# A change to a kernel

A Trainium2 kernel in Tile. Each change is traced through the code before it is run; then its result is given, and at the end why.

## The kernel

This version passes the check below. Lines that stand in the diff are not repeated here, as marked.

~~~python
# ... lines 1 to 4 stand in the diff
from concourse import mybir
from concourse.bass import ts
from concourse.masks import make_identity
from concourse._compat import with_exitstack
F32 = mybir.dt.float32
U32 = mybir.dt.uint32
I32 = mybir.dt.int32
AF = mybir.ActivationFunctionType
ALU = mybir.AluOpType
AX = mybir.AxisListType
PSUM = bass.MemoryType.PSUM
P = 128
THETA = 10000.0
SCALE_BASE = 64
NEG = -1.0e30
LOWEST = -3.0e38
@with_exitstack
def kernel_body(
    ctx: ExitStack,
    tc: tile.TileContext,
    x: bass.AP,
    w_q: bass.AP,
    w_k: bass.AP,
    w_v: bass.AP,
    w_o: bass.AP,
    gate_w: bass.AP,
    w_gate_up: bass.AP,
    w_down: bass.AP,
    sh_gate_up: bass.AP,
    sh_down: bass.AP,
    rope: bass.AP,
    out: bass.AP,
):
    nc = tc.nc
    B, S, D = x.shape
    HD = rope.shape[1]
    NH = w_q.shape[1] // HD
    NKV = w_k.shape[1] // HD
    GRP = NH // NKV
    E = gate_w.shape[0]
    I = w_down.shape[1]
    SI = sh_down.shape[0]
    K = 2
    assert HD == P and S % P == 0 and S <= 512 and D % P == 0
    NC = D // P
    NQ = S // P
# ... lines 51 to 95 stand in the diff
    wo = wat.tile([P, NH, D], F32, name="wo")
# ... lines 97 to 115 stand in the diff
        out=mask, in_=mask, compare_op=ALU.is_ge, fill=NEG,
        base=S - P, pattern=[[-1, S]], channel_multiplier=1,
    )
    zero = const.tile([P, D], F32, name="zero")
    nc.gpsimd.memset(zero, 0.0)
# ... lines 121 to 126 stand in the diff
    nc.gpsimd.affine_select(
        out=before, in_=before, compare_op=ALU.is_gt, fill=0.0,
        base=0, pattern=[[1, P]], channel_multiplier=-1,
    )
    ones = const.tile([P, P], F32, name="ones")
    nc.gpsimd.memset(ones, 1.0)
    steps = const.tile([P, NT], F32, name="steps")
    nc.gpsimd.iota(
        steps, pattern=[[P, NT]], base=0, channel_multiplier=0,
        allow_small_or_imprecise_dtypes=True,
    )
    iota_b = const.tile([1, NB], F32, name="iota_b")
    nc.gpsimd.iota(
# ... lines 140 to 165 stand in the diff
            out=upto, in_=upto, compare_op=ALU.is_ge, fill=0.0,
            base=0, pattern=[[1, E], [-1, E]], channel_multiplier=0,
        )
        gwT = rt.tile([P, NC, E], F32, name="gwT")
        tp = ps_tr.tile([P, S], F32, name="tp")
# ... lines 171 to 183 stand in the diff
        sc = rt.tile(full, F32, name="r_sc")
        nc.vector.tensor_tensor(
# ... lines 186 to 202 stand in the diff
        pick = [rt.tile(full, F32, name=f"r_p{k}") for k in range(K)]
        for k in range(K):
            nc.vector.tensor_copy(wts[:, k, :], m8[:, :, k])
            nc.vector.tensor_tensor(
                pick[k], ie, idx[:, :, k : k + 1].to_broadcast(full), ALU.is_equal
# ... lines 208 to 213 stand in the diff
            nxt = rt.tile(full, F32, name=f"r_run{shift}")
# ... lines 215 to 225 stand in the diff
            cmp, cnt[:, 1, :].unsqueeze(2).to_broadcast(sq),
            steps.unsqueeze(1).to_broadcast(sq), ALU.is_gt,
        )
        nb = rt.tile([P, E], F32, name="r_nb")
        nc.vector.tensor_reduce(nb, cmp, AX.X, ALU.add)
        cum = rt.tile([P, E, E], F32, name="r_cum")
        nc.vector.tensor_tensor(
            cum, nb.unsqueeze(1).to_broadcast([P, E, E]), upto, ALU.mult
# ... lines 234 to 239 stand in the diff
            base, base, float(P), cnt[:, 0, :], ALU.mult, ALU.add
        )
        pos = rt.tile(full, F32, name="r_pos")
        nc.vector.tensor_sub(pos, run, both)
# ... lines 244 to 254 stand in the diff
            le, iota_b.unsqueeze(2).to_broadcast(wide),
            end[0:1, :].unsqueeze(1).to_broadcast(wide), ALU.is_ge,
        )
        ex = rt.tile([1, NB], F32, name="r_ex")
# ... lines 259 to 368 stand in the diff
            v_sb[b] = w2.tile([P, NQ, NKV * HD], F32, name="v_sb")
        pv = ps_pr.tile([P, NKV * HD], F32, name="pr")
        for c in range(NC):
            nc.tensor.matmul(
                pv, xnT[:, c, ts(b * NQ + t, P)], wv[:, c, :],
                start=(c == 0), stop=(c == NC - 1),
            )
        nc.scalar.copy(v_sb[b][:, t, :], pv)
    def rotated(b, w, h, cs, sn, name, bufs):
        pr = ps_pr.tile([P, S], F32, name="pr")
        for c in range(NC):
            nc.tensor.matmul(
                pr, w[:, c, ts(h, HD)], xnT[:, c, ts(b, S)],
                start=(c == 0), stop=(c == NC - 1),
            )
        hh = HD // 2
        r = w2.tile([P, S], F32, name=name, bufs=bufs)
        t2 = w2.tile([P, S], F32, name="rot2")
# ... lines 387 to 422 stand in the diff
            nc.scalar.activation(
                pi, pi, AF.Exp, bias=nm[:, i : i + 1], scale=SCALE,
# ... lines 425 to 514 stand in the diff
    "L0_ffn_shared_gate_up", "L0_ffn_shared_down",
]
def _rope_tables(seq, head_dim):
    import numpy as np
    f = np.float32
    half = head_dim // 2
    inv_freq = f(1.0) / (f(THETA) ** (np.arange(half, dtype=f) / f(half)))
    pos = np.arange(seq, dtype=f)
    freqs = np.outer(pos, inv_freq).astype(f)
    freqs = np.concatenate([freqs, freqs], axis=-1)
    cos, sin = np.cos(freqs), np.sin(freqs)
    sin[:, :half] *= -1
    s = (pos + f(SCALE_BASE / 2.0)) / f(SCALE_BASE)
    s = np.broadcast_to(s[:, None], (seq, half))
    xs = np.stack([s, f(1.0) / s], axis=-1).reshape(seq, head_dim)
    kx = f(1.0) / xs
    tables = np.stack([cos * xs, sin * xs, cos * kx, sin * kx])
    return np.ascontiguousarray(tables.transpose(0, 2, 1)).astype(f)
def kernel(**inputs):
    import numpy as _np
    import concourse.bacc as _bacc
    import concourse.tile as _tile
    from concourse import mybir as _mybir
    from concourse.bass_utils import run_bass_kernel_spmd as _run
    nc = _bacc.Bacc("TRN2", target_bir_lowering=False, num_devices=1)
    arrays, args = {}, []
    def given(name, a):
        arrays[name] = a
        args.append(
            nc.dram_tensor(name, a.shape, _mybir.dt.from_np(a.dtype), kind="ExternalInput").ap()
        )
    for name in _INS:
        given(f"in_{name}_dram", _np.ascontiguousarray(inputs[name]))
    shape = inputs["L0_attn_x"].shape
    given("rope_dram", _rope_tables(shape[1], P))
    args.append(nc.dram_tensor("out_0_dram", shape, F32, kind="ExternalOutput").ap())
    with _tile.TileContext(nc) as tc:
        kernel_body(tc, *args)
    r = _run(nc, [arrays], core_ids=[0])
    return r.results[0]["out_0_dram"]
~~~

## The check

Each version is built for the chip and then run in the instruction-level simulator with its race detector on. The run must end, and the outputs must be finite and agree with the reference within bounds. A version can fail by a data race, a semaphore race, a deadlock, NaN or inf, wrong values, a read of memory that it has not written, or a refusal by the build. The simulator fills memory that was never written with NaN and refuses most reads of bytes that still belong to an earlier tile. Tile gives a tile its slot at its first write; tiles of one tag take their slots in the order in which the code first writes them, while other ready work may be reordered; a deadlock over slots is found when the kernel is built.

## Change 1, to the kernel above

~~~diff
--- before.py
+++ after.py
@@ -1,4 +1,5 @@
 import math
+from collections import defaultdict
 from contextlib import ExitStack
 import concourse.bass as bass
 import concourse.tile as tile
@@ -51,45 +52,35 @@
     NT = B * NQ
     SCALE = 1.0 / math.sqrt(HD)
     NB = NT * K + E - 1
-    IC = I // 2
-    assert I % 2 == 0 and IC <= P
+    IB = P // 2
+    IA = I - IB
+    assert IB < I and IA <= P
     NS = -(-SI // P)
     SC = -(-SI // NS)
     xf = x.flatten_outer_dims().rearrange("(n p) d -> p n d", p=P)
     of = out.flatten_outer_dims().rearrange("(n p) d -> p n d", p=P)
     xs_d = tc.dram_tile([NB * P, D], F32, name="xs_d")
     ys_d = tc.dram_tile([NB * P, D], F32, name="ys_d")
+    s_d = tc.dram_tile([(B - 1) * S, D], F32, name="s_d")
+    sf_d = s_d.rearrange("(n p) d -> p n d", p=P)
     const = ctx.enter_context(tc.tile_pool(name="const", bufs=1))
     keep = ctx.enter_context(tc.tile_pool(name="keep", bufs=1))
     small = ctx.enter_context(tc.tile_pool(name="small", bufs=3))
     wat = ctx.enter_context(tc.tile_pool(name="wat", bufs=1))
     w2 = ctx.enter_context(tc.tile_pool(name="w2", bufs=2))
-    ps_pr = ctx.enter_context(tc.tile_pool(name="ps_pr", bufs=1, space=PSUM))
+    ps_pr = ctx.enter_context(tc.tile_pool(name="ps_pr", bufs=2, space=PSUM))
     ps_sc = ctx.enter_context(tc.tile_pool(name="ps_sc", bufs=2, space=PSUM))
     ps_tr = ctx.enter_context(tc.tile_pool(name="ps_tr", bufs=2, space=PSUM))
     ps_o = ctx.enter_context(tc.tile_pool(name="ps_o", bufs=1, space=PSUM))
     ps_s = ctx.enter_context(tc.tile_pool(name="ps_s", bufs=1, space=PSUM))
     xn = keep.tile([P, NT, D], F32, name="xn")
     xnT = keep.tile([P, NC, NT * P], F32, name="xnT")
-    s_sb = keep.tile([P, NT - NQ, D], F32, name="s_sb")
+    s_sb = keep.tile([P, NQ, D], F32, name="s_sb")
     mv = keep.tile([P, NT, 2], F32, name="mv")
     rstd = keep.tile([P, NT], F32, name="rstd")
     wts = keep.tile([P, K, NT], F32, name="wts")
     slot = keep.tile([P, K, NT], U32, name="slot")
     blk = keep.tile([1, NB], I32, name="blk")
-    for b in range(B):
-        nc.sync.dma_start(xn[:, ts(b, NQ), :], xf[:, ts(b, NQ), :])
-    ident = const.tile([P, P], F32, name="ident")
-    make_identity(nc, ident)
-    eps_t = const.tile([P, 1], F32, name="eps_t")
-    nc.gpsimd.memset(eps_t, 1e-5)
-    iota_e = const.tile([P, E], F32, name="iota_e")
-    nc.gpsimd.iota(
-        iota_e, pattern=[[1, E]], base=0, channel_multiplier=0,
-        allow_small_or_imprecise_dtypes=True,
-    )
-    gw = const.tile([E, D], F32, name="gw")
-    nc.scalar.dma_start(gw, gate_w)
     wk = wat.tile([P, NC, NKV * HD], F32, name="wk")
     wv = wat.tile([P, NC, NKV * HD], F32, name="wv")
     wq = wat.tile([P, NC, NH * HD], F32, name="wq")
@@ -97,19 +88,27 @@
     rp = wat.tile([P, 4, S], F32, name="rp")
     sgu = wat.tile([P, NC, 2 * SI], F32, name="sgu")
     sd = wat.tile([P, NS, D], F32, name="sd")
-    nc.scalar.dma_start(wv, w_v.rearrange("(c p) n -> p c n", p=P))
-    nc.scalar.dma_start(wk, w_k.rearrange("(c p) n -> p c n", p=P))
-    nc.scalar.dma_start(rp, rope.rearrange("k p s -> p k s"))
-    for q in range(NKV):
+    gw = const.tile([E, D], F32, name="gw")
+    def load_wq(q):
         nc.sync.dma_start(
             wq[:, :, ts(q, GRP * HD)],
             w_q[:, ts(q, GRP * HD)].rearrange("(c p) n -> p c n", p=P),
         )
+    for n in range(NQ):
+        (nc.sync, nc.scalar)[n % 2].dma_start(xn[:, n, :], xf[:, n, :])
+    nc.scalar.dma_start(wk, w_k.rearrange("(c p) n -> p c n", p=P))
+    load_wq(0)
+    nc.scalar.dma_start(rp[:, 2:], rope[2:].rearrange("k p s -> p k s"))
+    nc.sync.dma_start(rp[:, :2], rope[:2].rearrange("k p s -> p k s"))
+    nc.scalar.dma_start(wv, w_v.rearrange("(c p) n -> p c n", p=P))
+    for b in range(1, B):
+        nc.sync.dma_start(xn[:, ts(b, NQ), :], xf[:, ts(b, NQ), :])
+    for q in range(1, NKV):
+        load_wq(q)
+    nc.sync.dma_start(gw, gate_w)
     nc.sync.dma_start(wo, w_o.rearrange("(h p) n -> p h n", p=P))
-    nc.sync.dma_start(sgu, sh_gate_up.rearrange("(c p) j -> p c j", p=P))
-    for c in range(NS):
-        m = min(SC, SI - c * SC)
-        nc.sync.dma_start(sd[:m, c, :], sh_down[c * SC : c * SC + m, :])
+    ident = const.tile([P, P], F32, name="ident")
+    make_identity(nc, ident)
     mask = wat.tile([P, S], F32, name="mask")
     nc.gpsimd.memset(mask, 0.0)
     nc.gpsimd.affine_select(
@@ -121,6 +120,15 @@
     nc.sync.dma_start(
         xs_d.rearrange("(b p) d -> p b d", p=P),
         zero.unsqueeze(1).to_broadcast([P, NB, D]),
+    )
+    nc.sync.dma_start(sgu, sh_gate_up.rearrange("(c p) j -> p c j", p=P))
+    for c in range(NS):
+        m = min(SC, SI - c * SC)
+        nc.sync.dma_start(sd[:m, c, :], sh_down[c * SC : c * SC + m, :])
+    iota_e = const.tile([P, E], F32, name="iota_e")
+    nc.gpsimd.iota(
+        iota_e, pattern=[[1, E]], base=0, channel_multiplier=0,
+        allow_small_or_imprecise_dtypes=True,
     )
     before = const.tile([P, P], F32, name="before")
     nc.gpsimd.memset(before, 1.0)
@@ -140,26 +148,27 @@
         iota_b, pattern=[[1, NB]], base=0, channel_multiplier=0,
         allow_small_or_imprecise_dtypes=True,
     )
-    for n in range(NT):
-        st = small.tile([P, nc.vector.BN_STATS_DIM], F32, name="st")
-        nc.vector.bn_stats(st, xn[:, n, :])
-        nc.vector.bn_aggr(mv[:, n, :], st)
-    std = small.tile([P, NT], F32, name="std", bufs=1)
-    nc.scalar.activation(std, mv[:, :, 1], AF.Sqrt, bias=eps_t)
-    nc.vector.reciprocal(rstd, std)
-    def prep(b):
-        for t in range(NQ):
-            n = b * NQ + t
+    def norm(b):
+        for n in range(b * NQ, (b + 1) * NQ):
+            st = small.tile([P, nc.vector.BN_STATS_DIM], F32, name="st")
+            nc.vector.bn_stats(st, xn[:, n, :])
+            nc.vector.bn_aggr(mv[:, n, :], st)
+        r = rstd[:, ts(b, NQ)]
+        nc.vector.tensor_scalar(r, mv[:, ts(b, NQ), 1], 1e-5, -0.5, ALU.add, ALU.pow)
+        for n in range(b * NQ, (b + 1) * NQ):
             nc.vector.tensor_scalar(
                 xn[:, n, :], xn[:, n, :], mv[:, n, 0:1], rstd[:, n : n + 1],
                 ALU.subtract, ALU.mult,
             )
-        for c in range(NC):
-            tp = ps_tr.tile([P, S], F32, name="tp")
-            for t in range(NQ):
-                nc.tensor.transpose(tp[:, ts(t, P)], xn[:, b * NQ + t, ts(c, P)], ident)
-            nc.scalar.copy(xnT[:, c, ts(b, S)], tp)
-    def route(rt):
+    def turn(b, c):
+        tp = ps_tr.tile([P, S], F32, name="tp")
+        for t in range(NQ):
+            nc.tensor.transpose(tp[:, ts(t, P)], xn[:, b * NQ + t, ts(c, P)], ident)
+        nc.scalar.copy(xnT[:, c, ts(b, S)], tp)
+    def route():
+        with tc.tile_pool(name="rt", bufs=1) as rt:
+            yield from route_in(rt)
+    def route_in(rt):
         upto = rt.tile([P, E, E], F32, name="upto")
         nc.gpsimd.memset(upto, 1.0)
         nc.gpsimd.affine_select(
@@ -171,13 +180,16 @@
         for c in range(NC):
             nc.tensor.transpose(tp[:, ts(c, E)], gw[:, ts(c, P)], ident[:E, :E])
         nc.vector.tensor_copy(gwT.rearrange("p c e -> p (c e)"), tp[:, : NC * E])
-        lg = ps_pr.tile([P, NT, E], F32, name="pr")
+        yield
+        lg = ps_s.tile([P, NT, E], F32, name="s")
         for n in range(NT):
             for c in range(NC):
                 nc.tensor.matmul(
                     lg[:, n, :], xnT[:, c, ts(n, P)], gwT[:, c, :],
                     start=(c == 0), stop=(c == NC - 1),
                 )
+            if n % NQ == NQ - 1:
+                yield
         full = [P, NT, E]
         top = rt.tile([P, NT], F32, name="r_top")
         nc.vector.tensor_reduce(top, lg, AX.X, ALU.max)
@@ -186,17 +198,21 @@
             sc, lg, top.unsqueeze(2).to_broadcast(full), ALU.subtract
         )
         nc.scalar.activation(sc, sc, AF.Exp)
+        yield
         tot = rt.tile([P, NT], F32, name="r_tot")
         nc.vector.tensor_reduce(tot, sc, AX.X, ALU.add)
         nc.vector.reciprocal(tot, tot)
         nc.vector.tensor_tensor(
             sc, sc, tot.unsqueeze(2).to_broadcast(full), ALU.mult
         )
+        yield
         m8 = rt.tile([P, NT, 8], F32, name="r_m8")
         i8 = rt.tile([P, NT, 8], U32, name="r_i8")
         for n in range(NT):
             nc.vector.max(m8[:, n, :], sc[:, n, :])
             nc.vector.max_index(i8[:, n, :], m8[:, n, :], sc[:, n, :])
+            if n % NQ == NQ - 1:
+                yield
         idx = rt.tile([P, NT, 8], F32, name="r_idx")
         nc.vector.tensor_copy(idx, i8)
         ie = iota_e.unsqueeze(1).to_broadcast(full)
@@ -208,6 +224,7 @@
             )
         both = rt.tile(full, F32, name="r_both")
         nc.vector.tensor_add(both, pick[0], pick[1])
+        yield
         run = both
         shift = 1
         while shift < NT:
@@ -215,11 +232,13 @@
             nc.vector.tensor_copy(nxt[:, :shift, :], run[:, :shift, :])
             nc.vector.tensor_add(nxt[:, shift:, :], run[:, shift:, :], run[:, : NT - shift, :])
             run, shift = nxt, 2 * shift
-        cn = ps_pr.tile([P, 2, E], F32, name="pr")
+        yield
+        cn = ps_s.tile([P, 2, E], F32, name="s")
         nc.tensor.matmul(cn[:, 0, :], before, run[:, NT - 1, :], start=True, stop=True)
         nc.tensor.matmul(cn[:, 1, :], ones, run[:, NT - 1, :], start=True, stop=True)
         cnt = rt.tile([P, 2, E], F32, name="r_cnt")
         nc.vector.tensor_copy(cnt, cn)
+        yield
         sq = [P, E, NT]
         cmp = rt.tile(sq, F32, name="r_cmp")
         nc.vector.tensor_tensor(
@@ -234,6 +253,7 @@
         )
         end = rt.tile([P, E], F32, name="r_end")
         nc.vector.tensor_reduce(end, cum, AX.X, ALU.add)
+        yield
         base = rt.tile([P, E], F32, name="r_base")
         nc.vector.tensor_sub(base, end, nb)
         nc.vector.scalar_tensor_tensor(
@@ -244,11 +264,13 @@
         nc.vector.tensor_tensor(
             pos, pos, base.unsqueeze(1).to_broadcast(full), ALU.add
         )
+        yield
         sf = rt.tile([P, K, NT], F32, name="r_sf")
         for k in range(K):
             nc.vector.tensor_mul(pick[k], pick[k], pos)
             nc.vector.tensor_reduce(sf[:, k, :], pick[k], AX.X, ALU.add)
         nc.vector.tensor_copy(slot, sf)
+        yield
         wide = [1, NB, E]
         le = rt.tile(wide, F32, name="r_le")
         nc.vector.tensor_tensor(
@@ -259,110 +281,127 @@
         nc.vector.tensor_reduce(ex, le, AX.X, ALU.add)
         nc.vector.tensor_scalar_min(ex, ex, float(E - 1))
         nc.vector.tensor_copy(blk, ex)
+    scattered = []
     def scatter(n):
         for k in range(K):
-            nc.gpsimd.indirect_dma_start(
+            i = nc.gpsimd.indirect_dma_start(
                 out=xs_d,
                 out_offset=bass.IndirectOffsetOnAxis(ap=slot[:, k, n : n + 1], axis=0),
                 in_=xn[:, n, :], in_offset=None,
             )
-    wg_t, wd_t, xsT_t, hid_t, hT_t = {}, {}, {}, {}, {}
+            for j in scattered:
+                tc.declare_no_dep(i.ins, j.ins, reason="no two pairs have the same slot")
+            scattered.append(i)
+    wg_t, wd_t, xsT_t, hT_t = {}, {}, {}, {}
+    def silu_times(h, g, u):
+        nc.scalar.activation(h, g, AF.Tanh, scale=0.5)
+        nc.vector.scalar_tensor_tensor(h, h, 1.0, g, ALU.add, ALU.mult)
+        nc.vector.scalar_tensor_tensor(h, h, 0.5, u, ALU.mult, ALU.mult)
     def block_load(i):
         e = nc.sync.value_load(blk[0:1, i : i + 1], min_val=0, max_val=E - 1)
         wg_t[i] = f2.tile([P, NC, 2 * I], F32, name="wg", bufs=3)
-        nc.sync.dma_start(
-            wg_t[i], w_gate_up[bass.ds(e, 1)].rearrange("o (c p) j -> p (o c) j", p=P)
-        )
-        wd_t[i] = f2.tile([IC, 2, D], F32, name="wd", bufs=3)
-        nc.sync.dma_start(
-            wd_t[i], w_down[bass.ds(e, 1)].rearrange("o (c p) d -> p (o c) d", p=IC)
-        )
+        wg = w_gate_up[bass.ds(e, 1)].rearrange("o (c p) j -> p (o c) j", p=P)
+        for t in range(2):
+            nc.sync.dma_start(wg_t[i][:, :, ts(t, IA)], wg[:, :, t * I : t * I + IA])
+        for t in range(2):
+            nc.sync.dma_start(
+                wg_t[i][:, :, 2 * IA + t * IB : 2 * IA + (t + 1) * IB],
+                wg[:, :, t * I + IA : (t + 1) * I],
+            )
+        wd_t[i] = f2.tile([P, 2, D], F32, name="wd", bufs=3)
+        wd = w_down[bass.ds(e, 1)].rearrange("o i d -> i (o d)")
+        nc.sync.dma_start(wd_t[i][:IA, 0, :], wd[:IA])
+        nc.sync.dma_start(wd_t[i][:IB, 1, :], wd[IA:])
+        xs = f2.tile([P, D], F32, name="xs", bufs=3)
+        nc.sync.dma_start(xs, xs_d[ts(i, P), :])
+        xsT_t[i] = xs
     def block_tokens(i):
-        xs = f2.tile([P, D], F32, name="xs", bufs=3)
-        nc.scalar.dma_start(xs, xs_d[ts(i, P), :])
+        xs = xsT_t.pop(i)
         tp = ps_tr.tile([P, S], F32, name="tp")
         for c in range(NC):
             nc.tensor.transpose(tp[:, ts(c, P)], xs[:, ts(c, P)], ident)
         xsT_t[i] = f2.tile([P, NC, P], F32, name="xsT")
-        nc.vector.tensor_copy(xsT_t[i].rearrange("p c t -> p (c t)"), tp[:, : NC * P])
+        nc.scalar.copy(xsT_t[i].rearrange("p c t -> p (c t)"), tp[:, : NC * P])
     def block_hidden(i):
         xsT, wg = xsT_t.pop(i), wg_t.pop(i)
-        gu = ps_sc.tile([P, S], F32, name="sc")
-        for c in range(NC):
-            nc.tensor.matmul(
-                gu[:, : 2 * I], xsT[:, c, :], wg[:, c, :],
-                start=(c == 0), stop=(c == NC - 1),
-            )
-        hid_t[i] = f2.tile([P, I], F32, name="hid")
-        nc.scalar.activation(hid_t[i], gu[:, :I], AF.Silu)
-        nc.vector.tensor_mul(hid_t[i], hid_t[i], gu[:, I : 2 * I])
-    def block_turn(i):
-        hid = hid_t.pop(i)
-        tp = ps_tr.tile([P, S], F32, name="tp")
-        for c in range(2):
-            nc.tensor.transpose(tp[:IC, ts(c, P)], hid[:, ts(c, IC)], ident)
-        hT_t[i] = f2.tile([IC, 2, P], F32, name="hT")
-        nc.scalar.copy(hT_t[i].rearrange("p c t -> p (c t)"), tp[:IC, : 2 * P])
+        gu = ps_pr.tile([P, 3, P], F32, name="pr")
+        for k, m in enumerate((IA, IA, P)):
+            for c in range(NC):
+                nc.tensor.matmul(
+                    gu[:m, k, :], wg[:, c, k * IA : k * IA + m], xsT[:, c, :],
+                    start=(c == 0), stop=(c == NC - 1),
+                )
+        hT = f2.tile([P, 2, P], F32, name="hT")
+        silu_times(hT[:IA, 0, :], gu[:IA, 0, :], gu[:IA, 1, :])
+        silu_times(hT[:IB, 1, :], gu[:IB, 2, :], gu[IB:, 2, :])
+        hT_t[i] = hT
     def block_down(i):
         hT, wd = hT_t.pop(i), wd_t.pop(i)
-        y = ps_o.tile([P, S], F32, name="po")
-        for c in range(2):
-            nc.tensor.matmul(y[:, :D], hT[:, c, :], wd[:, c, :], start=(c == 0), stop=(c == 1))
+        y = ps_s.tile([P, D], F32, name="s")
+        for c, m in enumerate((IA, IB)):
+            nc.tensor.matmul(y, hT[:m, c, :], wd[:m, c, :], start=(c == 0), stop=(c == 1))
         ys = f2.tile([P, D], F32, name="ys")
-        nc.vector.tensor_copy(ys, y[:, :D])
-        nc.scalar.dma_start(ys_d[ts(i, P), :], ys)
-    def experts():
-        stages = (block_load, block_tokens, block_hidden, block_turn, block_down)
-        for k in range(NB + len(stages) - 1):
-            for d, stage in enumerate(stages):
-                if 0 <= k - d < NB:
-                    stage(k - d)
-    def shared(b):
-        hsT = f2.tile([P, NS, S], F32, name="hsT", bufs=1)
+        nc.scalar.copy(ys, y)
+        nc.sync.dma_start(ys_d[ts(i, P), :], ys)
+    hsT_t = {}
+    def shared_hidden(b, c):
+        if c == 0:
+            hsT_t[b] = f2.tile([P, NS, S], F32, name="hsT", bufs=1)
+        m = min(SC, SI - c * SC)
+        g = ps_pr.tile([P, S], F32, name="pr")
+        u = ps_pr.tile([P, S], F32, name="pr")
+        for o, ps in ((0, g), (SI, u)):
+            for d in range(NC):
+                nc.tensor.matmul(
+                    ps[:m], sgu[:, d, o + c * SC : o + c * SC + m], xnT[:, d, ts(b, S)],
+                    start=(d == 0), stop=(d == NC - 1),
+                )
+        silu_times(hsT_t[b][:m, c, :], g[:m], u[:m])
+    def shared_down(b, t):
+        y = ps_s.tile([P, D], F32, name="s")
         for c in range(NS):
             m = min(SC, SI - c * SC)
-            g = ps_sc.tile([P, S], F32, name="sc")
-            u = ps_sc.tile([P, S], F32, name="sc")
-            for o, ps in ((0, g), (SI, u)):
-                for d in range(NC):
-                    nc.tensor.matmul(
-                        ps[:m], sgu[:, d, o + c * SC : o + c * SC + m], xnT[:, d, ts(b, S)],
-                        start=(d == 0), stop=(d == NC - 1),
-                    )
-            nc.scalar.activation(hsT[:m, c, :], g[:m], AF.Silu)
-            nc.vector.tensor_mul(hsT[:m, c, :], hsT[:m, c, :], u[:m])
-        for t in range(NQ):
-            y = ps_o.tile([P, S], F32, name="po")
-            for c in range(NS):
-                m = min(SC, SI - c * SC)
-                nc.tensor.matmul(
-                    y[:, :D], hsT[:m, c, ts(t, P)], sd[:m, c, :],
-                    start=(c == 0), stop=(c == NS - 1),
-                )
-            nc.scalar.copy(xn[:, b * NQ + t, :], y[:, :D])
+            nc.tensor.matmul(
+                y, hsT_t[b][:m, c, ts(t, P)], sd[:m, c, :],
+                start=(c == 0), stop=(c == NS - 1),
+            )
+        nc.scalar.copy(xn[:, b * NQ + t, :], y)
+    yk_t = {}
+    def gather(n):
+        for k in range(K):
+            yk_t[n, k] = f2.tile([P, D], F32, name="yk", bufs=4)
+            nc.gpsimd.indirect_dma_start(
+                out=yk_t[n, k], out_offset=None, in_=ys_d,
+                in_offset=bass.IndirectOffsetOnAxis(ap=slot[:, k, n : n + 1], axis=0),
+            )
     def combine(n):
         for k in range(K):
-            yk = f2.tile([P, D], F32, name="yk", bufs=4)
-            nc.gpsimd.indirect_dma_start(
-                out=yk, out_offset=None, in_=ys_d,
-                in_offset=bass.IndirectOffsetOnAxis(ap=slot[:, k, n : n + 1], axis=0),
-            )
             nc.vector.scalar_tensor_tensor(
-                xn[:, n, :], yk, wts[:, k, n : n + 1], xn[:, n, :], ALU.mult, ALU.add
-            )
+                xn[:, n, :], yk_t.pop((n, k)), wts[:, k, n : n + 1], xn[:, n, :],
+                ALU.mult, ALU.add,
+            )
+    HQ = NQ // 2
+    def reload(b, h):
+        r = slice(b * NQ + h * HQ, b * NQ + (h + 1) * HQ)
+        xr = f2.tile([P, HQ, D], F32, name="xr")
+        nc.sync.dma_start(xr, xf[:, r, :])
+        if b == B - 1:
+            return r, xr, s_sb[:, ts(h, HQ), :]
+        sr = f2.tile([P, HQ, D], F32, name="sr", bufs=1)
+        nc.sync.dma_start(sr, sf_d[:, r, :])
+        return r, xr, sr
     def gate(b):
         g = xn[:, ts(b, NQ), :]
-        nc.scalar.activation(g, g, AF.Silu)
+        th = f2.tile([P, NQ, D], F32, name="gth", tag="hsT", bufs=1)
+        nc.scalar.activation(th, g, AF.Tanh, scale=0.5)
+        nc.vector.scalar_tensor_tensor(g, th, 1.0, g, ALU.add, ALU.mult)
+    def finish(b, h):
+        r, xr, s = reload(b, h)
+        o = s if b == B - 1 else xn[:, r, :]
+        nc.vector.scalar_tensor_tensor(o, xn[:, r, :], 0.5, s, ALU.mult, ALU.mult)
+        nc.vector.tensor_add(o, o, xr)
         if b < B - 1:
-            finish(b, 0, NQ, s_sb[:, ts(b, NQ), :])
-    def finish(b, t, m, s):
-        r = slice(b * NQ + t, b * NQ + t + m)
-        xr = f2.tile([P, NQ, D], F32, name="xr", bufs=1)
-        nc.sync.dma_start(xr[:, :m, :], xf[:, r, :])
-        o = xn[:, r, :]
-        nc.vector.tensor_mul(o, o, s)
-        nc.gpsimd.tensor_tensor(o, o, xr[:, :m, :], ALU.add)
-        nc.sync.dma_start(of[:, r, :], o)
+            nc.sync.dma_start(of[:, r, :], o)
     v_sb, kT, qT, prob, oT = {}, {}, {}, {}, {}
     def value(b, t):
         if t == 0:
@@ -387,36 +426,36 @@
         nc.vector.tensor_mul(r, pr, rp[:, cs, :])
         nc.vector.tensor_mul(t2[:hh], pr[hh:], rp[:hh, sn, :])
         nc.vector.tensor_mul(t2[hh:], pr[:hh], rp[hh:, sn, :])
-        nc.gpsimd.tensor_tensor(r, r, t2, ALU.add)
+        nc.vector.tensor_add(r, r, t2)
         return r
     def project(g):
         b, h = divmod(g, NH)
         if h % GRP == 0:
             kT[b, h // GRP] = rotated(b, wk, h // GRP, 2, 3, "kT", 2)
         qT[g] = rotated(b, wq, h, 0, 1, "qT", 3)
-        if b == 0 and h % 3 == 1 and h // 3 + 1 < B:
-            prep(h // 3 + 1)
-        if b + 1 < B and h >= NH - NQ:
-            value(b + 1, h - (NH - NQ))
-        if b == 1:
-            scatter(h)
     off = [P * i * (i + 1) // 2 for i in range(NQ + 1)]
-    def softmax(g):
+    def score(g, i):
         b, h = divmod(g, NH)
-        k = kT[b, h // GRP]
-        q = qT.pop(g)
-        pb = w2.tile([P, off[NQ]], F32, name="prob")
-        mx = small.tile([P, NQ], F32, name="mx")
-        for i in range(NQ):
-            w = (i + 1) * P
-            sc = ps_sc.tile([P, S], F32, name="sc")
-            nc.tensor.matmul(sc[:, :w], q[:, ts(i, P)], k[:, :w], start=True, stop=True)
-            nc.vector.tensor_tensor_reduce(
-                pb[:, off[i] : off[i + 1]], sc[:, :w], mask[:, S - w :],
-                1.0, LOWEST, ALU.add, ALU.max, mx[:, i : i + 1],
-            )
-        nm = small.tile([P, NQ], F32, name="nm")
-        nc.vector.tensor_scalar_mul(nm, mx, -SCALE)
+        if i == 0:
+            pb = w2.tile([P, off[NQ]], F32, name="prob", bufs=3)
+            mx = small.tile([P, NQ], F32, name="mx")
+            prob[g] = (pb, mx)
+        pb, mx = prob[g]
+        w = (i + 1) * P
+        sc = ps_sc.tile([P, S], F32, name="sc")
+        nc.tensor.matmul(
+            sc[:, :w], qT[g][:, ts(i, P)], kT[b, h // GRP][:, :w], start=True, stop=True
+        )
+        nc.vector.tensor_tensor_reduce(
+            pb[:, off[i] : off[i + 1]], sc[:, :w], mask[:, S - w :],
+            1.0, LOWEST, ALU.add, ALU.max, mx[:, i : i + 1],
+        )
+        if i == NQ - 1:
+            nm = small.tile([P, NQ], F32, name="nm")
+            nc.vector.tensor_scalar_mul(nm, mx, -SCALE)
+            prob[g] = (pb, nm)
+    def exponents(g):
+        pb, nm = prob[g]
         sums = small.tile([P, NQ], F32, name="sums")
         for i in range(NQ):
             pi = pb[:, off[i] : off[i + 1]]
@@ -425,90 +464,143 @@
                 accum_out=sums[:, i : i + 1],
             )
         prob[g] = (pb, sums)
-    def normalise(g):
-        pb, sums = prob[g]
-        ri = small.tile([P, NQ], F32, name="ri")
-        nc.vector.reciprocal(ri, sums)
-        for i in range(NQ):
-            pi = pb[:, off[i] : off[i + 1]]
-            nc.vector.tensor_scalar_mul(pi, pi, ri[:, i : i + 1])
-        prob[g] = pb
-    def transposed(g):
-        pb = prob.pop(g)
-        pT = w2.tile([P, NQ, S], F32, name="pT")
-        for i in range(NQ):
-            tp = ps_tr.tile([P, S], F32, name="tp")
-            for j in range(i + 1):
-                nc.tensor.transpose(
-                    tp[:, ts(j, P)], pb[:, off[i] + j * P : off[i] + (j + 1) * P], ident
-                )
-            nc.scalar.copy(
-                pT[:, : i + 1, ts(i, P)],
-                tp[:, : (i + 1) * P].rearrange("p (j q) -> p j q", q=P),
-            )
-        return pT
-    def weigh(g, pT):
+    def normalise(g, i):
+        if i == 0:
+            pb, sums = prob[g]
+            ri = small.tile([P, NQ], F32, name="ri")
+            nc.vector.reciprocal(ri, sums)
+            prob[g] = (pb, ri)
+        pb, ri = prob[g]
+        pi = pb[:, off[i] : off[i + 1]]
+        nc.vector.tensor_scalar_mul(pi, pi, ri[:, i : i + 1])
+    pT_t = {}
+    def transposed(g, i):
+        if i == 0:
+            pT_t[g] = w2.tile([P, NQ, S], F32, name="pT", bufs=1)
+        pb = prob[g][0]
+        tp = ps_tr.tile([P, S], F32, name="tp")
+        for j in range(i + 1):
+            nc.tensor.transpose(
+                tp[:, ts(j, P)], pb[:, off[i] + j * P : off[i] + (j + 1) * P], ident
+            )
+        nc.scalar.copy(
+            pT_t[g][:, : i + 1, ts(i, P)],
+            tp[:, : (i + 1) * P].rearrange("p (j q) -> p j q", q=P),
+        )
+    def weigh(g):
         b, h = divmod(g, NH)
+        pT = pT_t.pop(g)
         po = ps_o.tile([P, S], F32, name="po")
         for j in range(NQ):
             nc.tensor.matmul(
                 po[:, j * P :], v_sb[b][:, j, ts(h // GRP, HD)], pT[:, j, j * P :],
                 start=(j == 0), stop=(j == NQ - 1),
             )
-        oT[g] = w2.tile([P, S], F32, name="oT")
+        oT[g] = w2.tile([P, S], F32, name="oT", bufs=2 * GRP)
         nc.scalar.copy(oT[g], po)
-    PB = 512 // D
-    acc = {}
-    def output(g):
-        b, h = divmod(g, NH)
-        o = oT.pop(g)
-        if h == 0:
-            acc[b] = [ps_s.tile([P, PB, D], F32, name=f"s{k}") for k in range(NQ // PB)]
+    def output(q, t):
+        b, k = divmod(q, NKV)
+        s = ps_s.tile([P, D], F32, name="s")
+        for j in range(GRP):
+            nc.tensor.matmul(
+                s, oT[q * GRP + j][:, ts(t, P)], wo[:, k * GRP + j, :],
+                start=(j == 0), stop=(j == GRP - 1),
+            )
+        a = s_sb[:, t, :]
+        last = k == NKV - 1
+        if last and b == B - 1:
+            o = xn[:, b * NQ + t, :]
+            nc.vector.scalar_tensor_tensor(o, o, 0.5, s, ALU.mult, ALU.mult)
+            nc.vector.tensor_add(o, o, a)
+            nc.sync.dma_start(of[:, b * NQ + t, :], o)
+            return
+        if k == 0:
+            nc.vector.tensor_copy(a, s)
+        else:
+            nc.vector.tensor_add(a, a, s)
+        if last:
+            nc.sync.dma_start(sf_d[:, b * NQ + t, :], a)
+    at = defaultdict(list)
+    def put(s, f, *args):
+        at[int(s)].append((f, args))
+    def fill(s):
+        for f, args in at.pop(s, ()):
+            f(*args)
+    G = B * NH
+    router = route()
+    for t in range(NQ):
+        put(1 + t, value, 0, t)
+    for b in range(1, B):
+        put(4 * b - 3, norm, b)
+        for c in range(NC):
+            put(4 * b + 1 + 2 * c, turn, b, c)
+    ROUTED = 4 * (NH - NQ)
+    for k in range(ROUTED - 16):
+        put(16 + k, next, router, None)
+    for b in range(1, B):
         for t in range(NQ):
-            nc.tensor.matmul(
-                acc[b][t // PB][:, t % PB, :], o[:, ts(t, P)], wo[:, h, :],
-                start=(h == 0 and t % PB == 0), stop=(h == NH - 1),
-                skip_group_check=True,
-            )
-        if h == NH - 1:
-            for k, a in enumerate(acc.pop(b)):
-                if b < B - 1:
-                    nc.vector.tensor_copy(s_sb[:, ts(b * (NQ // PB) + k, PB), :], a)
-                else:
-                    finish(b, k * PB, PB, a)
-    prep(0)
-    for t in range(NQ):
-        value(0, t)
-    G = B * NH
-    first = G - NH
-    for g in range(G + 3):
-        if g == NH - 4:
-            with tc.tile_pool(name="rt", bufs=1) as rt:
-                route(rt)
-            f2 = ctx.enter_context(tc.tile_pool(name="f2", bufs=2))
-        if g == first + 2:
-            experts()
-            for b in range(B):
-                shared(b)
-        pT = None
-        if 0 <= g - 2 < G:
-            pT = transposed(g - 2)
-        if 0 <= g - 1 < G:
-            softmax(g - 1)
-        if g < G:
-            project(g)
-        if 0 <= g - 1 < G:
-            normalise(g - 1)
-        if pT is not None:
-            weigh(g - 2, pT)
-        if 0 <= g - 3 < G:
-            output(g - 3)
-        n = (g - first - 4) * 2
-        if 0 <= n < NT:
-            combine(n)
-            combine(n + 1)
-            if n % NQ == NQ - 2:
-                gate(n // NQ)
+            put(4 * (b * NH - NQ + t) + 2, value, b, t)
+    for n in range(NT):
+        put(ROUTED + n, scatter, n)
+    FIRST = ROUTED + NT + 6
+    LAST = 4 * (G - 13)
+    for i in range(NB):
+        s = FIRST + i * (LAST - FIRST) / NB
+        put(s - 4, block_load, i)
+        put(s, block_tokens, i)
+        put(s + 2, block_hidden, i)
+        put(s + 4, block_down, i)
+    pieces = NS + NQ
+    for b in range(B):
+        for k in range(pieces):
+            s = FIRST + 2 + (b * pieces + k) * (4 * (G - 5) - FIRST - 2) / (B * pieces)
+            if k < NS:
+                put(s, shared_hidden, b, k)
+            else:
+                put(s, shared_down, b, k - NS)
+    for n in range(NT):
+        s = LAST + 6 + 1.9 * n
+        put(s, gather, n)
+        put(s + 3, combine, n)
+        if n % NQ == NQ - 1:
+            put(s + 4, gate, n // NQ)
+            if n // NQ < B - 1:
+                put(s + 6, finish, n // NQ, 0)
+                put(s + 8, finish, n // NQ, 1)
+    for h in range(2):
+        put(4 * (G + 2 + h) + 3, finish, B - 1, h)
+    ET = mybir.EngineType
+    with tc.manual_schedule(engines={ET.PE, ET.DVE, ET.Activation, ET.SP}):
+        norm(0)
+        for c in range(NC):
+            turn(0, c)
+        for g in range(G + 2 * GRP):
+            a, n, w, q = g - 2, g - 3, g - 4, g - 2 * GRP
+            if 4 * g == ROUTED:
+                for _ in router:
+                    pass
+                f2 = ctx.enter_context(tc.tile_pool(name="f2", bufs=2))
+            for i in range(NQ):
+                if 0 <= a < G:
+                    score(a, i)
+                if 0 <= n < G:
+                    normalise(n, i)
+                if 0 <= w < G:
+                    transposed(w, i)
+                if i == 2:
+                    fill(4 * g)
+            if 0 <= a < G:
+                exponents(a)
+            if g < G:
+                project(g)
+            fill(4 * g + 1)
+            if 0 <= w < G:
+                weigh(w)
+            fill(4 * g + 2)
+            if q >= 0:
+                output(q // GRP, q % GRP)
+            fill(4 * g + 3)
+        assert not at
 _INS = [
     "L0_attn_x", "L0_attn_Wq", "L0_attn_Wk", "L0_attn_Wv", "L0_attn_Wo",
     "L0_ffn_gate_w", "L0_ffn_w_gate_up", "L0_ffn_w_down",
~~~

### Trace

1. Hunks in diff order.
- Import of `defaultdict`.
- Sizes: IB = 64, IA = I − 64. New DRAM tile `s_d`. `ps_pr` goes to 2 buffers. `s_sb` shrinks to NQ tiles.
- Loads are reordered and split.
- `norm` uses add/pow in place of Sqrt and reciprocal. `turn` is split from `prep`.
- `route` becomes a generator, with `lg` and `cn` moved to `ps_s` tag "s".
- `scatter` declares no dependence between pairs of scatters.
- Expert stages use transposed hidden values. Silu is built from Tanh.
- `gate` takes a tile with `tag="hsT", bufs=1`. `finish` and `reload` read `sf_d`.
- Attention is cut into pieces: `prob` bufs 3, `pT` bufs 1, `oT` bufs 2*GRP. `output` works per head group.
- A step table `at` is drained by `fill`, under `manual_schedule` for PE, DVE, Activation and SP.

2. Sizes are not printed, so they are taken from the code. The old `if b == 1: scatter(h)` covers NT tiles by NH heads, so NT = NH. New `output(q // GRP, q % GRP)` covers NQ tiles, so GRP = NQ. With S = 512, NQ = 4, B = 4: NT = NH = 16, NKV = 4, G = 64. Then ROUTED = 48, FIRST = 70, LAST = 204, and the loop runs g = 0..71, steps 0..287. The findings below are rechecked with other sizes.

3. PSUM: 2 + 2 + 2 + 1 + 1 = 8 banks; before it was 1 + 2 + 2 + 1 plus the accumulators. `gu` is 3·128·4 = 1536 bytes, one bank. Its three groups each finish before the next `start`. The Trainium skill's PSUM page says the first matmul clears bits, not data, so the finished columns survive.

4. Operands of `silu_times`: `h` lies in SBUF and `g` or `u` in PSUM, one PSUM tensor per instruction. The value is (tanh(g/2)+1)·g·0.5·u, which is silu(g)·u. `gu[IB:, 2, :]` starts at partition 64 and holds the up columns, matching `wg_t[i][:, :, 2 * IA + t * IB : ...]`. `hT` rows past IA or IB are never read, since `block_down` uses `hT[:m, c, :]`.

5. Does `lg`, held across yields in the single "s" slot, meet `output` in between? `next` runs at steps 16, 17, and so on: gwT at 16, `lg` matmuls at 17 to 20, the last reads at 21. `cn` opens and closes at 29. `output` first runs at g = 8, the end of step 34. The last `turn` is at 4·3+1+2(NC−1), which is 15 for NC = 2. No overlap at these sizes.

6. Attention rotation. At g, `prob` of g−2, g−3 and g−4 are live: three slots. `oT`: at g = 4q+11, heads 4q to 4q+7 are live, eight slots, and the next head is written after the outputs of that iteration. `pT` with one buffer is written by ACT and read by `weigh` in the same iteration. `qT` is read two iterations after `project`. `v_sb` of b is ready by g = 16b−1 and needed at 16b+4. These close.

7. `s_sb` reuse: for b < 3 the total goes to `sf_d` at k = 3. For b = 2 that is g = 52..55, and `finish(2, 0)` comes at int(236.9) = 236, later. For b = 3, `finish` at steps 267 and 271 forms x + 0.5·g·(partial through k = 2) in `s_sb`. The k = 2 outputs for t = 0..3 are at g = 64..67, each before the matching fill. The k = 3 outputs at g = 68..71 then add 0.5·g·s. The value is whole.

8. Experts: scatters at 48..63, first `block_load` at 66, last `block_down` before 208, first `gather` at 210. `yk` holds two pairs: `combine(n)` stands at s+3 and `gather(n+2)` at s+3.8, in that insertion order even within one step. Closed.

9. Now tag "hsT", with one slot. Its users are `hsT_t[b]` and `th = f2.tile([P, NQ, D], F32, name="gth", tag="hsT", bufs=1)`. When does each begin and end?
Shared pieces: s = 72 + (b·pieces + k)·164/(4·pieces). For b = 3 they run from 195. With NS = 2 (six pieces), the hidden pieces are at 195 and 201, and the down pieces at 208, 215, 222 and 229. With NS = 1 the last is at 227; with NS = 4, at 230.
`gate(0)`: n = 3, s = 204+6+5.7 = 215.7, plus 4 gives step 219.
So `gate(0)` comes between `hsT_t[3]`'s first write and its last read.

10. Can `gate(0)` simply wait? Its first write is `nc.scalar.activation(th, g, AF.Tanh, scale=0.5)` on Activation, at g = 54, `fill(4 * g + 3)`. The only slot belongs to `hsT_t[3]` until the PE matmuls of `shared_down(3, 3)` at step 229. The Activation queue is in order, and the manual schedule names both Activation and PE, so later ACT copies stay behind the Tanh.

11. Can PE reach step 229 without those copies? At g = 55, `transposed(51, i)` takes `tp` from `ps_tr` with two slots. Each is emptied by `nc.scalar.copy(pT_t[g]...)`, traced after the gate. The transposes for i = 0 and 1 can use the two slots; i = 2 needs the ACT copy of i = 0. That copy stands behind the Tanh, the Tanh waits for `shared_down(3, 3)`, and that stands behind the i = 2 transpose on PE. The cycle is closed.

12. Does it depend on the inferred sizes? `gate(0)` is near 4G−36. The last down piece is near 4G−20 minus one piece's spacing. The order would turn only for a spacing above about 16 steps; here it is at most 164/20, about 8. For B = 3, NH = 12 the spacing is at most 120/15 = 8. The cycle remains.

13. Other places: `declare_no_dep` between scatters rests on distinct slots, since each (token, k) pair gets its own position. `ALU.pow` on VectorE is a point on which the Trainium skill does not say. The SBUF total cannot be formed without the weight sizes.

14. Weighing: one certain fault is found, independent of timing. `gth` is put into the single "hsT" slot in the middle of `hsT_t[3]`'s life, and the fixed PE and ACT orders make a cycle. It would be met when the schedule is built, before any value is computed. The forecast is a deadlock; what remains uncertain is the inferred sizes and how strictly the manual schedule holds the order.

Verdict before the run: it deadlocks (chance of passing: 14 in 100).

### Result

The version deadlocked.

~~~text
DeadlockException: Deadlock detected!
Tile gth_6540 (needed by I-6541, InstActivation from kernel.py::396) is waiting for a slot of tag 'hsT' of pool 'f2' (bufs=1); all of that tag's slots are held by hsT_5939.
Tile yk_6615 (needed by I-6618, InstDMACopy from kernel.py::373) is waiting for a slot of tag 'yk' (without tag= or offset=, a tile's tag is its name) of pool 'f2' (bufs=4); all of that tag's slots are held by yk_6511, yk_6515, yk_6543, yk_6547.
Tile sc_6571 (needed by I-6572, InstMatmult from kernel.py::446) is waiting for a slot of tag 'sc' (without tag= or offset=, a tile's tag is its name) of pool 'ps_sc' (bufs=2); all of that tag's slots are held by sc_6553, sc_6563.
If the tiles on a line above must be live at the same time, raise bufs= for their tag or give some of them another tag.
  line 643, in kernel: with _tile.TileContext(nc) as tc:
~~~

## Why change 1 failed

Another version passed the same check. Against the failing version:

~~~diff
--- before.py
+++ after.py
@@ -115,6 +115,8 @@
         out=mask, in_=mask, compare_op=ALU.is_ge, fill=NEG,
         base=S - P, pattern=[[-1, S]], channel_multiplier=1,
     )
+    eps_t = const.tile([P, 1], F32, name="eps_t")
+    nc.gpsimd.memset(eps_t, 1e-5)
     zero = const.tile([P, D], F32, name="zero")
     nc.gpsimd.memset(zero, 0.0)
     nc.sync.dma_start(
@@ -148,13 +150,16 @@
         iota_b, pattern=[[1, NB]], base=0, channel_multiplier=0,
         allow_small_or_imprecise_dtypes=True,
     )
-    def norm(b):
+    def stats(b):
         for n in range(b * NQ, (b + 1) * NQ):
             st = small.tile([P, nc.vector.BN_STATS_DIM], F32, name="st")
             nc.vector.bn_stats(st, xn[:, n, :])
             nc.vector.bn_aggr(mv[:, n, :], st)
-        r = rstd[:, ts(b, NQ)]
-        nc.vector.tensor_scalar(r, mv[:, ts(b, NQ), 1], 1e-5, -0.5, ALU.add, ALU.pow)
+    def spread(lo, hi):
+        r = rstd[:, lo * NQ : hi * NQ]
+        nc.scalar.activation(r, mv[:, lo * NQ : hi * NQ, 1], AF.Sqrt, bias=eps_t)
+        nc.vector.reciprocal(r, r)
+    def norm(b):
         for n in range(b * NQ, (b + 1) * NQ):
             nc.vector.tensor_scalar(
                 xn[:, n, :], xn[:, n, :], mv[:, n, 0:1], rstd[:, n : n + 1],
@@ -390,9 +395,9 @@
         sr = f2.tile([P, HQ, D], F32, name="sr", bufs=1)
         nc.sync.dma_start(sr, sf_d[:, r, :])
         return r, xr, sr
-    def gate(b):
-        g = xn[:, ts(b, NQ), :]
-        th = f2.tile([P, NQ, D], F32, name="gth", tag="hsT", bufs=1)
+    def gate(b, h):
+        g = xn[:, b * NQ + h * HQ : b * NQ + (h + 1) * HQ, :]
+        th = f2.tile([P, HQ, D], F32, name="gth", tag="sr", bufs=1)
         nc.scalar.activation(th, g, AF.Tanh, scale=0.5)
         nc.vector.scalar_tensor_tensor(g, th, 1.0, g, ALU.add, ALU.mult)
     def finish(b, h):
@@ -531,7 +536,10 @@
     for t in range(NQ):
         put(1 + t, value, 0, t)
     for b in range(1, B):
-        put(4 * b - 3, norm, b)
+        put(b, stats, b)
+    put(4, spread, 1, B)
+    for b in range(1, B):
+        put(4 * b, norm, b)
         for c in range(NC):
             put(4 * b + 1 + 2 * c, turn, b, c)
     ROUTED = 4 * (NH - NQ)
@@ -563,7 +571,8 @@
         put(s, gather, n)
         put(s + 3, combine, n)
         if n % NQ == NQ - 1:
-            put(s + 4, gate, n // NQ)
+            for h in range(2):
+                put(s + 4 + h, gate, n // NQ, h)
             if n // NQ < B - 1:
                 put(s + 6, finish, n // NQ, 0)
                 put(s + 8, finish, n // NQ, 1)
@@ -571,6 +580,8 @@
         put(4 * (G + 2 + h) + 3, finish, B - 1, h)
     ET = mybir.EngineType
     with tc.manual_schedule(engines={ET.PE, ET.DVE, ET.Activation, ET.SP}):
+        stats(0)
+        spread(0, 1)
         norm(0)
         for c in range(NC):
             turn(0, c)
~~~

The rule comes from the message and the check: a tile gets its slot at its first write, and `th = f2.tile([P, NQ, D], F32, name="gth", tag="hsT", bufs=1)` shares one slot with `hsT_t[b]`. With the sizes the trace inferred, `shared_hidden(3, 0)` stands at step 195 and the last `shared_down` at 227 to 230, for NS from 1 to 4. `gate(0)` stands at 219. So the Tanh waits for hsT_5939, likely `hsT_t[3]`.

By its name and by the waits in the message, `manual_schedule` keeps the listed engines in code order. The gate's `scalar_tensor_tensor` on DVE needs `th`, so the later `tensor_tensor_reduce` of `score` stands behind it. In the next iteration `score` takes both `sc` slots and the third is refused: sc_6571 waits on sc_6553 and sc_6563. PE stops there, short of the `shared_down` that would free hsT_5939. yk_6615 waits on `combine`, also behind DVE.

The kernel before the change wrote `nc.scalar.activation(g, g, AF.Silu)` in place and took no slot. The repair's `tag="sr"`, with halves of HQ, cures it: the tag's other user is read within its own `finish`, and `th` within its own `gate`. The split `norm` has no part in it.

On a chip. The build stops while the instructions are being ordered, so no program exists and nothing reaches a chip.

The trace in hindsight. Steps 9 and 10 decided it: the single "hsT" slot, with `gate(0)` at 219 before the last `shared_down`. The recount gives the same steps.

Step 11 names the wrong stopping point: "i = 2 needs the ACT copy of i = 0". `score(a, i)` comes before `transposed(w, i)`, so PE stops earlier, at the `sc` matmul, held up by DVE behind the gate; the message lists `sc`, not `tp`. The trace left DVE out.

Step 12: "at most 120/15 = 8" is wrong; B = 3, NH = 12 gives G = 36, FIRST = 50 and 72/15 = 4.8. The order stays the same.

Step 2's sizes were inferred; the order of the `yk` ids fits them. `ALU.pow` stays open: the passing version drops it.

To carry over. When a new tile borrows another's single-buffer tag under a fixed engine order, place its first write against the last read of every other user of that tag, and follow each listed engine past the waiting instruction.
